# A change to a kernel

A Trainium2 kernel in raw Bass. Each change is traced through the code before it is run; then its result is given, and at the end why.

## The inputs

From the reference program:

~~~python
kernel_name = 'mk_gps_d1_gnn_r8_9af66a'
~~~

The reference program's inputs, by name, type and shape:

~~~text
x: float32 [12500, 256]
src: int32 [200000]
dst: int32 [200000]
edge_weight: float32 [200000]
L0_gnn_W_l: float32 [256, 256]
L0_gnn_b_l: float32 [256]
L0_gnn_W_r: float32 [256, 256]
L0_mix_Wq: float32 [256, 256]
L0_mix_Wk: float32 [256, 256]
L0_mix_Wv: float32 [256, 256]
L0_mix_Wm: float32 [256, 256]
L0_mix_W1: float32 [512, 512]
L0_mix_W2: float32 [512, 256]
L0_mix_g1: float32 [256]
L0_mix_b1: float32 [256]
L0_mix_g2: float32 [256]
L0_mix_b2: float32 [256]
L0_ffn_attention_mask: float32 [8, 1, 1, 512]
L0_ffn_wr: float32 [256, 1]
L0_ffn_br: float32 [1]
L0_ffn_w1: float32 [256, 1024]
L0_ffn_b1: float32 [1024]
L0_ffn_w2: float32 [1024, 256]
L0_ffn_b2: float32 [256]
~~~

## The kernel

This version passes the check below. Parts that the changes do not touch are left out, as marked.

~~~python
import numpy as np
import concourse.bass as bass
from concourse import mybir
from contextlib import ExitStack
f32 = mybir.dt.float32
f16 = mybir.dt.float16
f32r = mybir.dt.float32r
i32 = mybir.dt.int32
ALU = mybir.AluOpType
ACT = mybir.ActivationFunctionType
AX = mybir.AxisListType
P = 128
N, D, E = 12500, 256, 200000
NBLK = -(-N // P)
NPAD = NBLK * P
LASTROWS = N - (NBLK - 1) * P
NSUP = NBLK // 2
SB = 2 * P
TPG = 4
GE = TPG * P
KG, MG = 2, 6
NG = NSUP * (KG + MG)
RING = 6
TAIL = 7
MFULL = NSUP - TAIL
FULLG, RESTE = E // GE, E % GE
CH = -(-NG // P)
LASTC = FULLG - (CH - 1) * P
PADNODE = NPAD - 1
# ... lines 30 to 40 left out
CAND = (1 << DIGIT) - 1
PCH = 14
NPCH = NBLK // PCH
CHALF = (NPCH - NPCH // 2, NPCH // 2)
FSTEPS = -(-NSEL // 2)
FSLOTS = 3
BPB = 7
LNS, LNT = 4, 3
OHN = 4
GPAD = (NG * GE - E) // P
NBATCH = NBLK // BPB
LASTCUT = ((0, 4), (4, BPB))
GROW = 2 * D + 4
# ... lines 54 to 61 stand in the diff
    for i in range(min(unroll, n)):
        body(i, i, 0)
    end = (n - tail) // unroll
    if end > 1:
        with eng.Fori(1, end) as j:
            for s in range(unroll):
                body(j * unroll + s, s, j)
    for i in range(max(end, 1) * unroll, n):
        body(i, i % unroll, i // unroll)
def alone(eng, stood):
    eng.sem_inc(stood, 1)
class Chain:
    def __init__(self, eng, sem):
        self.eng, self.sem, self.base, self.n = eng, sem, 0, 0
# ... lines 76 to 81 left out
def build(nc, x, src, dst, W_l, b_l, W_r, Wq, Wk, Wv, Wm, W1, W2, g1, b1, g2, b2, wr, br, w1, fb1, w2, fb2, out):
    ds = bass.ds
    ctx = ExitStack()
    with ctx:
        def sb(name, shape, dt=f32):
            return ctx.enter_context(nc.sbuf_tensor(name, shape, dt))
        def sem(name):
            return ctx.enter_context(nc.semaphore(name))
        xtab = nc.dram_tensor("xtab", (NPAD, 2 * D), f16, kind="Internal").ap()
        bounds_d = nc.dram_tensor("bounds_d", (CH * P, 2), i32, kind="Internal").ap()
        q_d = nc.dram_tensor("q_d", (NSUP, P, 2 * SB), f32, kind="Internal").ap()
        xt_d = nc.dram_tensor("xt_d", (NSUP, P, 2 * SB), f32, kind="Internal").ap()
        r_d = nc.dram_tensor("r_d", (NPAD, D), f32, kind="Internal").ap()
        lin_d = nc.dram_tensor("lin_d", (NPAD, D), f32, kind="Internal").ap()
        coef_d = nc.dram_tensor("coef_d", (NPAD, GCOEF), f32, kind="Internal").ap()
        def rows(t, i, n=2):
            return t.rearrange("(b p) c -> p b c", p=P)[:, ds(i, n) if not isinstance(i, int) else slice(i, i + n), :]
        def turned(t, i):
            return t[ds(i, 1) if not isinstance(i, int) else slice(i, i + 1), :, :].rearrange("o p c -> p (o c)")
        def flat(v):
            return v.rearrange("p a b -> p (a b)")
        with nc.sbuf_tensor("agg", [P, NBLK, AGW], f32) as agg:
# ... lines 104 to 109 left out
        split_raw = sb("split_raw", [P, NBLK, AGW], f32r)
        gath_raw = sb("gath_raw", [P, RING * TPG * GROW // 2])
        gath = gath_raw[:, :].bitcast(f16).rearrange("p (s c) -> p s c", c=GROW)
        wq_s = sb("wq_s", [P, 2, D])
# ... lines 114 to 119 left out
        dstF = sb("dstF", [P, NG, TPG])
        srcI = sb("srcI", [P, NG, TPG], i32)
# ... lines 122 to 136 left out
        ones = sb("ones", [P, P])
# ... lines 138 to 144 left out
        onehot = sb("onehot", [P, OHN, TPG, P], f16)
        bnd = sb("bnd", [1, NG, 3], i32)
# ... lines 147 to 151 left out
        small_i = sb("small_i", [P, 2 * CH], i32)
# ... lines 153 to 155 left out
        work = sb("work", [P, 7184])
        edges_i = work[:, 0:2 * CH * GE].bitcast(i32).rearrange("p (a c e) -> p a c e", a=2, c=CH)
        edges_f = work[:, 0:2 * CH * GE].rearrange("p (a c e) -> p a c e", a=2, c=CH)
        wlr_n = work[:, 2 * CH * GE:2 * CH * GE + 4 * D].rearrange("p (a n) -> p a n", n=D)
# ... lines 160 to 167 left out
        ps = ctx.enter_context(nc.psum_tensor("ps", [P, 8, 512], f32))
        BA, BB, BC, BD, BE, BF, BG = range(7)
# ... lines 170 to 172 left out
        def bank(b, shape=(2, 256)):
            return part(ps[:, b, :], 0, shape)
        cst = sem("cst")
        stood = sem("stood")
# ... lines 177 to 193 left out
        ln_xn = sem("ln_xn")
        ln_var = sem("ln_var")
        ln_ve_set = sem("ln_ve_set")
        ln_rstd = sem("ln_rstd")
        ln_hi = sem("ln_hi")
        ln_lo = sem("ln_lo")
        ln_tab = sem("ln_tab")
        res_set = sem("res_set")
        ln_out = [sem(f"ln_out{i}") for i in range(LNT)]
        own_dve = sem("own_dve")
        own_act = sem("own_act")
        oh_ready = sem("oh_ready")
# ... lines 206 to 211 stand in the diff
        bnd_step = sem("bnd_step")
        sum_read = sem("sum_read")
        bnd_tab = sem("bnd_tab")
        k_x_in = [sem(f"k_x_in{i}") for i in range(3)]
        k_xn = sem("k_xn")
        k_xT_ps = sem("k_xT_ps")
        k_xnT = sem("k_xnT")
        k_kv_ps = sem("k_kv_ps")
        k_q_ps = sem("k_q_ps")
        k_kmin = sem("k_kmin")
        k_qmin = sem("k_qmin")
        k_kexp = sem("k_kexp")
# ... lines 224 to 230 left out
        q_out = [sem(f"q_out{i}") for i in range(3)]
# ... lines 232 to 295 left out
        ln_t = [gath_raw[:, s * BPB * D:(s + 1) * BPB * D].bitcast(f16).rearrange("p (b c) -> p b c", c=2 * D)
# ... lines 297 to 301 left out
        kx = [part(work, 512 * s, (2, D)) for s in range(3)]
        kxn = part(work, 1536, (2, D))
        kxT = [part(work, 2048 + 512 * s, (2, SB)) for s in range(3)]
        kmin = part(work, 3584, (2, D))
        kk_s = part(work, 4096, (2, D))
        vaug = part(work, 4608, (2, 2, P + 1))
        qmin = part(work, 5136, (2, SB))
        qout = [part(work, 5648 + 512 * s, (2, SB)) for s in range(3)]
        mx = [part(work, 512 * s, (2, D)) for s in range(2)]
        mxT = [part(work, 1024 + 512 * s, (2, SB)) for s in range(2)]
        mq = [part(work, 2048 + 512 * s, (2, SB)) for s in range(2)]
        mmsgT = part(work, 3072, (2, SB))
        mynT = part(work, 3584, (2, SB))
        mmsg = myn = part(work, 4096, (2, D))
        mh1 = part(work, 4608, (4, SB))
        mr = [part(work, 5632 + 512 * s, (2, D)) for s in range(2)]
        gr = [part(work, 512 * s, (2, D)) for s in range(4)]
        glin = [w1_s[:, s, :].rearrange("p (a b) -> p a b", a=2) for s in range(GRING)]
        gma = [part(work, 2048 + 512 * s, (2, D)) for s in range(2)]
        gaT = [part(work, 3072 + 512 * s, (2, SB)) for s in range(2)]
        gbase = [part(gath_raw, 512 * s, (2, D)) for s in range(GRING)]
        gx1 = [part(work, 4096 + 512 * s, (2, D)) for s in range(GXRING)]
        gkeep = gath_raw[:, 512 * GRING:512 * GRING + 2560]
        gmv = part(gkeep, 0, (NBLK, 2))
        gf, gb, gg, gdot, gve, grc = (gkeep[:, 256 + 128 * k:256 + 128 * k + NBLK] for k in range(6))
# ... lines 327 to 332 stand in the diff
        raw_c, raw_n = (work[0:1, a:a + NG - 1] for a in (6480, 5136))
        pool2 = agg[:, :, :].rearrange("p b c -> p (b c)")
        pool2r = split_raw[:, :, :].rearrange("p b c -> p (b c)")
        topk = dstF[:, :, :].rearrange("p g t -> p (g t)")
        s_tab = part(topk, 0, (HALFD, 16))[:, :, 0:CAND]
        s_unit = part(topk, 64, (HALFD, 16))[:, :, 0:CAND]
        s_cand, s_next, s_counts, s_got = (topk[:, a:a + CAND] for a in (128, 144, 160, 176))
        s_found, s_prefix, s_left, s_above = (topk[:, a:a + 1] for a in (192, 193, 194, 195))
        s_key, s_half = (topk[:, a:a + NBLK].bitcast(i32) for a in (300, 400))
        s_hi, s_low, s_over, s_keys = (topk[:, a:a + NBLK] for a in (500, 600, 700, 800))
        s_rk, s_rcol, s_rpos = (topk[:, a:a + NBLK].bitcast(i32) for a in (900, 1000, 1100))
        s_blk, s_lan = (topk[:, a:a + NSEL] for a in (1200, 1264))
        topk16 = srcI[:, :, :].rearrange("p g t -> p (g t)").bitcast(f16)
# ... lines 346 to 350 left out
        sel_idx = pool2[:, 1168:1168 + 2 * NSEL].bitcast(i32).rearrange("p (c k) -> p c k", k=2)
        s_ge = pool2[:, 18432:18432 + NBLK * CAND // 2].bitcast(f16).rearrange("p (b k) -> p b k", k=CAND)
        s_oh, s_is, s_pc = ([pool2[:, a + w * k:a + w * k + PCH * m // 2].bitcast(f16).rearrange("p (b m) -> p b m", b=PCH)
                             for k in range(2)] for a, w, m in ((15360, 1024, P), (17408, 512, NSEL), (18432, 1024, 2 * NSEL)))
        fstg = [pool2[:, 1760 + 4 * k:1764 + 4 * k].bitcast(i32).rearrange("p (c k) -> p c k", k=2) for k in range(FSLOTS)]
# ... lines 356 to 367 left out
        fh_l = part(pool2r, 8192, (HF // P, SB))
        fw1_l = part(pool2r, 10752, (2, HF))
        fw2_l = part(pool2r, 10752 + 2 * HF, (HF // P, D))
        def seg_values(eng, etype, g0, n):
            table = bnd[0:1, :, :].rearrange("o g k -> o (g k)")
            ap = table[0:1, 3 * g0:3 * g0 + 3 * n] if isinstance(g0, int) else table[0:1, ds(g0 * 3, 3 * n)]
            _, v = nc.values_load_multi_w_load_instructions(
                ap, engines=[etype], min_val=0, max_val=NBLK,
                skip_runtime_bounds_check_because="block numbers of node numbers below NPAD")
            return [tuple(v[3 * t:3 * t + 3]) for t in range(n)]
        def k_place(s, j, t):
            return KG * s + t, j
        def m_first(i):
# ... lines 381 to 386 stand in the diff
            if isinstance(i, int):
                return place(m_first(i) + t)
            slot, use = place(KG * NSUP + t)
            return slot, use + i
        tail = list(range(NG - TAIL, NG))
        key_loads = [(wq_s[:, :, :], Wq.rearrange("(k p) n -> p k n", p=P)),
                     (wkv_s[:, :, 0:D], Wk.rearrange("(k p) n -> p k n", p=P)),
                     (wkv_s[:, :, D:2 * D], Wv.rearrange("(k p) n -> p k n", p=P))]
        later_loads = [(wm_s[:, :, :], Wm.rearrange("(k p) n -> p k n", p=P)),
                       (w1_s[:, :, :], W1.rearrange("(k p) n -> p k n", p=P)),
                       (w2_s[:, :, :], W2.rearrange("(k p) n -> p k n", p=P)),
                       (bl_s[:, :], b_l.unsqueeze(0).to_broadcast([P, D])),
                       (g2_s[:, :], g2.unsqueeze(0).to_broadcast([P, D])),
# ... lines 400 to 410 left out
        def _(e):
            def ln_load(m):
                e.dma_start(ln_x[m], rows(x, m * BPB, BPB)).then_inc(ln_x_in[m % LNS], 16)
            def ln_store(m):
                e.wait_ge(ln_lo, m + 1)
                e.dma_start(rows(xtab, m * BPB, BPB), ln_t[m % LNT]).then_inc(ln_out[m % LNT], 16)
            def ln_store_last(m):
                for h, (a, z) in enumerate(LASTCUT):
                    e.wait_ge(ln_lo, m + 1 + h)
                    e.dma_start(rows(xtab, m * BPB + a, z - a), ln_t[m % LNT][:, a:z, :]).then_inc(ln_out[m % LNT], 16)
            ln_load(0)
            ln_load(1)
            for a, t in ((0, src), (1, dst)):
                e.dma_start(edges_i[:, a, 0:CH - 1, :],
                            t[0:(CH - 1) * P * GE].rearrange("(c p e) -> p c e", p=P, e=GE)).then_inc(edges_in, 16)
            e.wait_ge(edges_pad, 2)
            o = (CH - 1) * P * GE
            for a, t in ((0, src), (1, dst)):
                e.dma_start(edges_i[0:LASTC, a, CH - 1, :],
                            t[o:FULLG * GE].rearrange("(p e) -> p e", e=GE)).then_inc(edges_in, 16)
                e.dma_start(edges_i[LASTC:LASTC + 1, a, CH - 1, 0:RESTE],
                            t[FULLG * GE:E].rearrange("(p e) -> p e", p=1)).then_inc(edges_in, 16)
# ... lines 433 to 447 left out
            for i in range(2):
                e.dma_start(kx[i], rows(x, 2 * i)).then_inc(k_x_in[i], 16)
            e.wait_ge(bnd_out, 16)
            e.dma_start(raw_i, bounds_d[0:NG, :].rearrange("(o g) k -> o (g k)", o=1)).then_inc(bnd_in, 16)
            with nc.allow_non_contiguous_dma("a few hundred biases"):
                for to, of in later_loads:
                    e.dma_start(to, of).then_inc(wts_in, 16)
            def k_io(i, s, j):
                if not (isinstance(i, int) and i >= NSUP - 2):
                    if past(i, 1):
                        e.wait_ge(k_xn, i)
                    e.dma_start(kx[(s + 2) % 3], rows(x, 2 * i + 4)).then_inc(k_x_in[(s + 2) % 3], 16)
                e.wait_ge(k_xnT, i + 1)
                e.dma_start(turned(xt_d, i), flat(kxT[s])).then_inc(xt_out[s], 16)
                e.wait_ge(k_Q, i + 1)
                e.dma_start(turned(q_d, i), flat(qout[s])).then_inc(q_out[s], 16)
            steps(e, k_io, NSUP, 3, 2)
            for s in range(3):
                e.wait_ge(q_out[s], 16 * len(range(s, NSUP, 3)))
                e.wait_ge(xt_out[s], 16 * len(range(s, NSUP, 3)))
            e.wait_ge(k_acc, NSUP)
            def m_load(i, s):
                e.dma_start(mx[s], rows(x, 2 * i)).then_inc(m_x_in[s], 16)
                e.dma_start(flat(mq[s]), turned(q_d, i)).then_inc(m_q_in[s], 16)
            def m_load_xT(i, s):
                e.dma_start(flat(mxT[s]), turned(xt_d, i)).then_inc(m_xT_in[s], 16)
            m_load(0, 0)
            m_load_xT(0, 0)
# ... lines 476 to 497 stand in the diff
                s = i % GRING
                e.dma_start(glin[s], rows(lin_d, 2 * i)).then_inc(g_in[s], 16)
                e.dma_start(gr[s], rows(r_d, 2 * i)).then_inc(g_in[s], 16)
            e.wait_ge(l_ps, NSUP)
            e.wait_ge(m_xs, NSUP)
            for k in range(2):
                e.wait_ge(r_out[k], 16 * (GRING // 2))
                e.wait_ge(l_out[k], 16 * (GRING // 2))
            for i in range(GRING):
                g_load(i)
            l_store(NSUP - 1, (NSUP - 1) % 2)
            e.wait_ge(m_r, NSUP)
# ... lines 510 to 536 left out
        def _(e):
            e.memset(edges_i[:, 0, CH - 1, :], 0).then_inc(edges_pad, 1)
            e.memset(edges_i[:, 1, CH - 1, :], PADNODE).then_inc(edges_pad, 1)
            e.memset(ones[:, :], 1.0).then_inc(cst, 1)
# ... lines 541 to 544 left out
            e.affine_select(out=tri[:, :], in_=ones[:, :], compare_op=ALU.is_gt, fill=0.0,
                            base=0, pattern=[[1, P]], channel_multiplier=-1).then_inc(cst, 1)
            hm = headm[:, :].rearrange("p (h d) -> p h d", d=DH)
            e.affine_select(out=hm, in_=ones[:, :].rearrange("p (h d) -> p h d", d=DH), compare_op=ALU.is_ge, fill=0.0,
# ... lines 549 to 552 left out
            e.affine_select(out=lastvalid[:, :], in_=ones[:, 0:1], compare_op=ALU.is_gt, fill=0.0,
# ... lines 554 to 560 left out
            e.wait_ge(edges_in, 96)
            for a in range(2):
                e.tensor_copy(edges_f[:, a, :, :], edges_i[:, a, :, :]).then_inc(edges_cast, 1)
            for m in range(NBATCH):
                e.wait_ge(ln_lo, m + 1 if m < NBATCH - 1 else m + len(LASTCUT))
                end = (m + 1) * BPB * D if m < NBATCH - 1 else NBLK * AGW
                e.memset(allsums[:, m * BPB * D:end], 0.0).then_inc(agg_zero, 1)
            e.wait_ge(src_ev, CH)
            ln_sent(e, NBATCH)
            e.memset(gath[:, :, 2 * D:2 * D + 1], 1.0).then_inc(ones_set, 1)
            for g in range(NG):
                s = g % RING
                if g >= RING:
# ... lines 574 to 580 stand in the diff
                        in_offset=bass.IndirectOffsetOnAxis(ap=srcI[:, g, t:t + 1], axis=0)
                    ).then_inc(rows_in[s], 16)
            e.wait_ge(s_idx, 1)
            for s in range(GRING):
                e.wait_ge(base_out[s], 16 * len(range(s, NSUP, GRING)))
            e.wait_ge(coef_out, 16)
            def f_gather(i, s, n):
                c = sel_idx[:, ds(2 * i, n), :] if not isinstance(i, int) else sel_idx[:, 2 * i:2 * i + n, :]
                e.tensor_copy(fstg[s][:, 0:n, :], c).then_inc(fstage[s], 1)
            def f_io(i, s, j):
                end = isinstance(i, int) and i == FSTEPS - 1
                n, r = (1, LASTSEL) if end else (2, P)
                if past(i, FSLOTS):
                    e.wait_ge(f_out[s], 32 * j)
                    alone(e, stood)
                f_gather(i, s, n)
                e.wait_ge(fstage[s], j + 1)
                alone(e, stood)
# ... lines 599 to 607 left out
            def scatter(i, s, n, r):
                e.wait_ge(f_o, i + 1)
                alone(e, stood)
# ... lines 611 to 614 left out
            steps(e, f_io, FSTEPS, FSLOTS, 2)
# ... lines 616 to 618 left out
        def _(e):
# ... lines 620 to 629 left out
            def ln_stats(m):
# ... lines 631 to 635 left out
                alone(e, stood)
# ... lines 637 to 656 left out
            def dst_chunk(c):
                n = min(P, NG - c * P)
                e.wait_ge(tr_ps, CH + c + 1)
                v.tensor_copy(dstF[:, c * P:c * P + n, :],
                              bank((CH + c) % 8, (TPG, P)).rearrange("p t g -> p g t")[:, 0:n, :]).then_inc(tr_ev, 1)
# ... lines 662 to 691 left out
            for k in range(2):
                v.memset(ps[:, BG + k, 0:AGW], 0.0).then_inc(seg_added, 1)
            v.tensor_copy(ps[:, BF, 0:P], iotaf[:, :]).then_inc(iota_ps, 1)
# ... lines 695 to 698 left out
            tab.link(v.tensor_tensor(raw_c, lo[:, 1:NG], hi[:, 0:NG - 1], ALU.is_ge))
            tab.link(v.scalar_tensor_tensor(out=raw_n, in0=hi[:, 0:NG - 1], scalar=1.0, in1=lo[:, 1:NG],
                                            op0=ALU.add, op1=ALU.subtract))
            tab.link(v.tensor_tensor(raw_n, raw_n, raw_c, ALU.mult))
            tab.link(v.tensor_tensor(bnd[:, 1:NG, 1], raw_n, lo[:, 1:NG], ALU.add))
            tab.link(v.scalar_tensor_tensor(out=raw_n, in0=hi[:, 0:NG - 1], scalar=float(NBLK), in1=raw_c,
                                            op0=ALU.subtract, op1=ALU.mult))
            tab.link(v.tensor_scalar(bnd[:, 1:NG, 0], raw_n, float(NBLK), None, ALU.add))
# ... lines 707 to 712 left out
            def one_hot(g, b, p, columns):
                e.wait_ge(seg_done, p + 1)
                c = dsts[:, g * TPG:(g + 1) * TPG] if isinstance(g, int) else dsts[:, ds(g * TPG, TPG)]
                shape = [P, TPG, P]
                v.scalar_tensor_tensor(out=onehots[:, ds(p % OHN * TPG, TPG), :],
                                       in0=ps[:, columns:columns + 1, 0:P].to_broadcast(shape),
                                       scalar=blkbase[:, ds(b, 1)], in1=c.unsqueeze(2).to_broadcast(shape),
                                       op0=ALU.add, op1=ALU.is_equal).then_inc(oh_ready, 1)
            def add_before():
                b, k, p = e.snap(before), e.snap(full), e.snap(since)
                e.wait_ge(seg_done, p + OHN)
                own_sum = ps[:, ds(BG + k % 2, 1), 0:AGW]
                v.tensor_tensor(agg[:, ds(b, 1), :], agg[:, ds(b, 1), :], own_sum, ALU.add).then_inc(sum_read, 1)
                e.wait_ge(sum_read, k + 1)
                v.tensor_scalar(own_sum, nought[:, :].unsqueeze(1).to_broadcast([P, 1, AGW]), 1.0, None, ALU.mult).then_inc(seg_added, 1)
                e.reg_add(full, full, 1)
            def seg(g, columns, first, more, end):
                p = e.snap(pair)
                one_hot(g, first, p, columns)
                e.reg_add(pair, pair, 1)
                with e.If(more < end):
                    with e.Fori(more, end) as b:
                        q = e.snap(pair)
                        one_hot(g, b, q, columns)
                        add_before()
                        e.reg_mov(before, held)
                        e.reg_mov(held, b)
                        e.reg_mov(since, q)
                        e.reg_add(pair, pair, 1)
            opening = seg_values(e, mybir.EngineType.DVE, 0, 1)[0][0]
            e.reg_mov(held, opening)
            e.reg_mov(before, opening)
            def k_body(i, s, j):
                spans = seg_values(e, mybir.EngineType.DVE, KG * i, KG)
                seg(KG * i, BF, *spans[0])
                e.wait_ge(k_kv_ps, i + 1)
                v.tensor_scalar(kmin, bank(BC), 0.0, None, ALU.min).then_inc(k_kmin, 1)
                seg(KG * i + 1, BF, *spans[1])
# ... lines 751 to 758 left out
                if past(i, 3):
                    e.wait_ge(q_out[s], 16 * j)
                v.scalar_tensor_tensor(out=qout[s], in0=bank(BB), scalar=0.0, in1=qmin,
                                       op0=ALU.max, op1=ALU.add).then_inc(k_Q, 1)
            steps(e, k_body, NSUP, 3)
            e.wait_ge(k_acc, NSUP)
            v.tensor_copy(ps[:, BA, 0:P], iotaf[:, :]).then_inc(iota_ps, 1)
            e.wait_ge(iota_ps, 2)
            for c in range(2):
                a = ps[:, BE, c * (P + 1):c * (P + 1) + P]
                v.scalar_tensor_tensor(out=kvbd[c], in0=a, scalar=1.0 / N, in1=headm[:, :],
                                       op0=ALU.mult, op1=ALU.mult)
                last = v.tensor_copy(small[:, 42 + c:43 + c], ps[:, BE, c * (P + 1) + P:(c + 1) * (P + 1)])
# ... lines 772 to 777 left out
            def norm_stats(src, k, var_sem, base):
                own.at(base)
                for u in range(2):
                    last = v.bn_stats(ln_st[k][:, u, :], src[:, u, :])
                own.link(last)
                alone(e, stood)
# ... lines 784 to 803 left out
            def m_body(i, s, j):
                g0 = m_first(i)
                spans = seg_values(e, mybir.EngineType.DVE, g0, m_groups(i))
                ch = own_m + 10 * i - (10 if past(i, 2) else 5 if past(i, 1) else 0)
                seg(g0, BA, *spans[0])
# ... lines 809 to 814 left out
                for c in range(2):
                    a = c * (2 * P + HPC)
                    last = v.tensor_scalar(mden[:, :].rearrange("p (u c h) -> p u c h", u=2, c=2)[:, :, c, :],
                                           ps[:, BB:BC + 1, a:a + HPC], ATT_EPS, 1.0 / N, ALU.add, ALU.mult)
# ... lines 819 to 821 left out
                v.tensor_tensor(heads(mmsg), heads(ps[:, BB:BC + 1, HPC:HPC + D]),
                                mden[:, :].rearrange("p (u h) -> p u h", u=2).unsqueeze(3).to_broadcast([P, 2, HEADS, DH]),
                                ALU.mult).then_inc(m_msg, 1)
                seg(g0 + 1, BA, *spans[1])
# ... lines 826 to 829 left out
                for t in range(2, 4):
                    seg(g0 + t, BA, *spans[t])
                e.wait_ge(m_y_ps, i + 1)
                norm_stats(bank(BC), 0, m_v1, ch)
                seg(g0 + 4, BA, *spans[4])
                if past(i, 1):
                    l_even(i - 1, 1 - s, j - 1 + s)
                for t in range(5, m_groups(i)):
                    seg(g0 + t, BA, *spans[t])
            steps(e, m_body, MFULL, 2)
            for i in range(MFULL, NSUP):
                m_body(i, i % 2, i // 2)
            last_two = [(i, own_m + 10 * NSUP - 10 + 5 * k) for k, i in enumerate((NSUP - 2, NSUP - 1))]
            for t, g in enumerate(tail):
                seg(g, BA, *seg_values(e, mybir.EngineType.DVE, g, 1)[0])
# ... lines 845 to 853 left out
            e.wait_ge(grp_used, NG)
# ... lines 855 to 871 left out
            v.tensor_copy(ones16, ones[:, :])
# ... lines 873 to 926 left out
            bits = s_hi.bitcast(i32)
# ... lines 928 to 938 left out
            def search(keys, first):
                v.memset(s_prefix, 0.0)
                own.link(v.tensor_copy(s_cand, s_tab[:, 0, :]))
                for r in range(HALFD):
                    n = first + r
# ... lines 944 to 952 left out
                    own.link(v.tensor_reduce(s_counts, part(ps[:, BA, :], 0, (PCH, CAND)).rearrange("p b k -> p k b"),
# ... lines 954 to 971 left out
            def ranked(n):
                e.wait_ge(s_tot, n)
                v.tensor_copy(s_held, ps[0:NBLK, BB, 0:P]).then_inc(s_cnt, 1)
                e.wait_ge(s_tot, n + 1)
            ranked(NDIG + 1)
            own.link(v.tensor_scalar(s_left, ps[:, BA, 0:1], -1.0, float(KK), ALU.mult, ALU.add))
            own.link(v.scalar_tensor_tensor(out=s_ties, in0=ps[:, BC, 0:NBLK], scalar=s_left, in1=s_eq,
# ... lines 979 to 981 left out
            own.link(v.scalar_tensor_tensor(out=s_rk, in0=s_sel, scalar=-8192.0, in1=ps[:, BC, 0:NBLK],
# ... lines 983 to 999 left out
            own.link(v.tensor_scalar(s_blk, ps[:, BD, NSEL:2 * NSEL], float(P), None, ALU.mult))
            v.tensor_scalar(s_lan, ps[:, BD, 0:NSEL], float(NBLK), None, ALU.mult)
            own.link(v.tensor_tensor(sel_idx[:, :, 0], s_blk, ps[:, BD, 0:NSEL], ALU.add))
            v.tensor_tensor(sel_idx[:, :, 1], s_lan, ps[:, BD, NSEL:2 * NSEL], ALU.add).then_inc(s_idx, 1)
# ... lines 1004 to 1011 left out
            def f_norm(i, s, j):
                n = 1 if isinstance(i, int) and i == FSTEPS - 1 else 2
# ... lines 1014 to 1020 left out
            def f_body(i, s, j):
                n = 1 if isinstance(i, int) and i == FSTEPS - 1 else 2
                if not (isinstance(i, int) and i == FSTEPS - 1):
# ... lines 1024 to 1028 left out
                if not (isinstance(i, int) and i == FSTEPS - 1):
# ... lines 1030 to 1041 left out
            steps(e, f_body, FSTEPS, FSLOTS, 2)
        @block.scalar
        def _(e):
            a = nc.scalar
            own = Chain(e, own_act)
            def src_chunk(c):
                n = min(P, NG - c * P)
                e.wait_ge(tr_ps, c + 1)
                a.activation(srcI[:, c * P:c * P + n, :],
                             bank(c % 8, (TPG, P)).rearrange("p t g -> p g t")[:, 0:n, :], ACT.Copy).then_inc(src_ev, 1)
# ... lines 1052 to 1059 left out
            def ln_high(m, p, z, n):
                e.wait_ge(ln_xn, n)
                a.activation(ln_t[m % LNT][:, p:z, 0:D], ln_x[m][:, p:z, :], ACT.Copy).then_inc(ln_hi, 1)
# ... lines 1063 to 1078 left out
            for to, of in key_loads:
                e.dma_start(to, of).then_inc(wts_k, 16)
            e.wait_ge(tr_ps, 2 * CH + 2)
            def xn_of(to, of, i, done):
                for u in range(2):
                    k = 2 * i + u
                    c = slice(k, k + 1) if isinstance(k, int) else ds(k, 1)
                    last = a.activation(to[:, u, :], of[:, u, :], ACT.Identity, bias=nmr[:, c], scale=rstd[:, c])
# ... lines 1087 to 1091 left out
            a.activation(kxT[0], bank(BA), ACT.Copy).then_inc(k_xnT, 1)
            def k_body(i, s, j):
                more = not (isinstance(i, int) and i == NSUP - 1)
                s1 = (s + 1) % 3
                if more:
# ... lines 1097 to 1104 left out
                for u in range(2):
                    last = a.activation(vaug[:, u, :, 0:P], bank(BD)[:, u, :].rearrange("p (c n) -> p c n", c=2),
                                        ACT.Copy)
                if not more:
                    for c in range(2):
                        last = a.activation(vaug[:, 1, c, P:P + 1], lastvalid[:, :], ACT.Copy)
                last.then_inc(k_v, 1)
                if more:
# ... lines 1113 to 1116 left out
                    a.activation(kxT[s1], bank(BA), ACT.Copy).then_inc(k_xnT, 1)
                e.wait_ge(k_qmin, i + 1)
                a.activation(qmin, qmin, ACT.Exp).then_inc(k_qexp, 1)
            steps(e, k_body, NSUP, 3)
# ... lines 1121 to 1126 left out
            def m_normed(to, of, k, base, done):
                own.at(base)
                own.link(a.activation(ln_f2[k], ln_c2[k], ACT.Sqrt))
                for u in range(2):
                    last = a.activation(ln_b2[k][:, u:u + 1], ln_ng[k][:, u:u + 1], ACT.Copy,
                                        scale=ln_f2[k][:, u:u + 1])
                own.link(last)
                for u in range(2):
                    last = a.activation(to[:, u, :], of[:, u, :], ACT.Identity,
# ... lines 1136 to 1140 left out
            def m_body(i, s, j):
# ... lines 1142 to 1146 left out
                a.activation(mmsgT, bank(BB), ACT.Copy).then_inc(m_msgT, 1)
                e.wait_ge(m_v1, i + 1)
                m_normed(myn, bank(BC), 0, 4 * i - (2 if past(i, 1) else 0), m_yn)
                e.wait_ge(m_yT_ps, i + 1)
                for c in range(2):
                    last = a.activation(mynT[:, c, :], bank(BB)[:, c, :], ACT.Identity,
                                        bias=b1_s[:, c:c + 1], scale=g1_s[:, c:c + 1])
                last.then_inc(m_ynT, 1)
                e.wait_ge(m_x_in[s], 16 * j + 16)
                if past(i, 2):
                    e.wait_ge(r_out[s], 16 * j)
                for u in range(2):
                    k = 2 * i + u
# ... lines 1160 to 1165 stand in the diff
            m_norm2(NSUP - 1, 4 * NSUP - 2)
            def g_means(i, s):
                for u in range(2):
                    c = ds(2 * i + u, 1) if not isinstance(i, int) else slice(2 * i + u, 2 * i + u + 1)
                    last = a.activation(gma[s][:, u, :], agg[:, c, 0:D], ACT.Copy, scale=rcnt[:, c])
                last.then_inc(g_ma, 1)
            def g_turned(i, s):
                e.wait_ge(g_T_ps, i + 1)
                if i >= 2:
                    e.wait_ge(g_ps, i - 1)
                a.activation(gaT[s], bank(G_T[s]), ACT.Copy).then_inc(g_aT, 1)
            def g_root(q):
                b = slice(4 * q, min(4 * q + 4, NBLK))
# ... lines 1179 to 1209 left out
            a.activation(fw1_h, fw1_s, ACT.Copy).then_inc(f_wh, 1)
            a.activation(fw2_h, fw2_s, ACT.Copy).then_inc(f_wh, 1)
            for c in range(NPCH):
# ... lines 1213 to 1215 left out
                a.activation(s_pc[c % 2][:, :, 0:NSEL], s_is[c % 2], ACT.Copy, scale=pcol[:, 0:1]).then_inc(s_lane, 1)
            def f_copy(i, s):
# ... lines 1218 to 1220 left out
                a.activation(f_xh[s], bank(BA), ACT.Copy).then_inc(f_xT_h, 1)
            f_copy(0, 0)
            def f_high(i, h):
                e.wait_ge(f_g, 4 * i + h + 1)
                a.activation(fh_h[:, 2 * h:2 * h + 2, :], fh[:, 2 * h:2 * h + 2, :], ACT.Copy).then_inc(f_hh, 1)
            def f_body(i, s, j):
# ... lines 1227 to 1235 left out
                if not (isinstance(i, int) and i == FSTEPS - 1):
                    f_copy(i + 1, (s + 1) % FSLOTS)
            steps(e, f_body, FSTEPS, FSLOTS, 2)
        @block.tensor
        def _(e):
# ... lines 1241 to 1247 left out
            for k in range(2 * CH):
                for q in range(TPG):
                    last = t.transpose(bank(k % 8, (TPG, P))[:, q, :], edges_f[:, k // CH, k % CH, q * P:(q + 1) * P],
                                       ident[:, :])
                last.then_inc(tr_ps, 1)
            e.wait_ge(wlr_in, 32)
            e.wait_ge(src_ev, CH)
            for k in range(2):
                for i_ in range(2):
                    for o_ in range(2):
                        last = t.transpose(bank(k)[:, i_, o_ * P:(o_ + 1) * P],
                                           wlr_n[:, 2 * k + o_, i_ * P:(i_ + 1) * P], ident[:, :])
                last.then_inc(tr_ps, 1)
            e.wait_ge(wts_k, 16 * len(key_loads))
            e.wait_ge(tr_ev, CH + 2)
            def transposes(b, of):
                for u in range(2):
# ... lines 1265 to 1284 stand in the diff
                    e.reg_add(full, full, 1)
                e.reg_add(behind, full, -1)
                e.reg_alu(full, behind, 0, op=ALU.max)
                one = gath[:, TPG * slot, 2 * D:2 * D + 1]
                k = e.snap(full)
                t.matmul(ps[0:1, ds(BG + k % 2, 1), USED_AT:USED_AT + 1], one, one, start=False, stop=True,
                         skip_group_check=True).then_inc(grp_used, 1)
            e.wait_ge(bnd_tab, 1)
            e.wait_ge(ones_set, 1)
            e.wait_ge(agg_zero, NBATCH)
            t.matmul(ps[:, BE, 0:2 * (P + 1)], agg[:, 0, 0:P], agg[:, 1:3, 0:P + 1], start=True, stop=False,
                     skip_group_check=True)
            e.wait_ge(k_xn, 1)
            transposes(BA, kxn).then_inc(k_xT_ps, 1)
            def k_sums(i, end):
                e.wait_ge(k_K, i + 1)
                e.wait_ge(k_v, i + 1)
                for u in range(2):
                    for c in range(2):
                        last = t.matmul(ps[:, BE, c * (P + 1):(c + 1) * (P + 1)], kk_s[:, u, c * P:(c + 1) * P],
                                        vaug[:, u, c, :], start=False, stop=end and u == 1 and c == 1,
                                        skip_group_check=True)
                last.then_inc(k_acc, 1)
            def k_body(i, s, j):
                more = not (isinstance(i, int) and i == NSUP - 1)
# ... lines 1310 to 1321 left out
                spans = seg_values(e, mybir.EngineType.PE, KG * i, KG)
                seg(*k_place(s, j, 0), *spans[0])
                if more:
                    e.wait_ge(k_xn, i + 2)
                    transposes(BA, kxn).then_inc(k_xT_ps, 1)
                if past(i, 1):
                    e.wait_ge(k_Q, i)
                for o_ in range(2):
                    for c in range(2):
                        last = t.matmul(bank(BB)[:, o_, :], wq_s[:, c, o_ * P:(o_ + 1) * P], kxT[s][:, c, :],
                                        start=c == 0, stop=c == 1)
                last.then_inc(k_q_ps, 1)
                seg(*k_place(s, j, 1), *spans[1])
            steps(e, k_body, NSUP, 3)
# ... lines 1336 to 1341 stand in the diff
                    if h == 0:
                        e.wait_ge(l_ev, i)
                e.wait_ge(m_xT_in[s], 16 * j + 16)
                for o_ in (2 * h, 2 * h + 1):
                    for c in range(4):
                        last = t.matmul(bank(BD + h)[:, o_ % 2, :], w1_s[:, c, o_ * P:(o_ + 1) * P],
                                        (mxT[s] if c < 2 else mynT)[:, c % 2, :], start=c == 0, stop=c == 3)
                last.then_inc(m_h1_ps, 1)
            def m_mlp_out(i):
                e.wait_ge(m_h1, 2 * i + 2)
                if past(i, 1):
                    e.wait_ge(m_r, i)
                for u in range(2):
# ... lines 1355 to 1361 left out
                    for c in range(2):
                        last = t.matmul(bank(BD)[:, u, :], mxT[s][:, c, u * P:(u + 1) * P], wrT[:, c, :],
                                        start=c == 0, stop=c == 1)
                last.then_inc(l_ps, 1)
            def m_body(i, s, j):
                e.wait_ge(m_q_in[s], 16 * j + 16)
                if past(i, 1):
                    e.wait_ge(m_ynT, i)
                    e.wait_ge(m_yn, i)
                for u in range(2):
                    for c in range(2):
                        last = t.matmul(ps[:, BB + u, c * (P + HPC):(c + 1) * (P + HPC)], mq[s][:, c, u * P:(u + 1) * P],
                                        kvk[:, c, :], start=True, stop=True)
# ... lines 1375 to 1390 stand in the diff
                        last = t.matmul(bank(BC)[:, u, :], mmsgT[:, c, u * P:(u + 1) * P], wm_s[:, c, :],
                                        start=c == 0, stop=c == 1)
# ... lines 1393 to 1412 stand in the diff
                if k == 1:
                    l_product(i, i % 2)
                if k == 2:
                    m_mlp_out(i)
            def g_turn(i):
                e.wait_ge(g_ma, i + 1)
                if i >= 2:
                    e.wait_ge(g_aT, i - 1)
                transposes(G_T[i % 2], gma[i % 2]).then_inc(g_T_ps, 1)
            def g_linear(i):
                to = bank(GP[i % GBANKS])
                e.wait_ge(g_in[i % GRING], 32 * (i // GRING) + 32)
                if i >= GBANKS:
# ... lines 1426 to 1442 left out
            for r in range(NDIG):
                for c in range(NPCH):
                    if c in (0, CHALF[0]):
                        e.wait_ge(s_cnt, 2 * r + 1 + (c > 0))
                    last = t.matmul(ps[:, BA, 0:PCH * CAND], ones16, flat(s_ge[:, c * PCH:(c + 1) * PCH, :]),
                                    start=c == 0, stop=c == NPCH - 1)
                last.then_inc(s_tot, 1)
            def rank_of(of, n):
                t.matmul(ps[0:NBLK, BB, 0:P], of, ones16, start=True, stop=True).then_inc(s_tot, 1)
                t.matmul(ps[:, BC, 0:NBLK], tri16, of, start=True, stop=False)
                e.wait_ge(s_cnt, n)
                t.matmul(ps[:, BC, 0:NBLK], s_held, tri16[0:NBLK, 0:NBLK], start=False, stop=True).then_inc(s_tot, 1)
            e.wait_ge(s_cnt, 2 * NDIG + 1)
            t.matmul(ps[:, BA, 0:1], ones[:, :], s_above, start=True, stop=True)
# ... lines 1457 to 1459 left out
            for c in range(NPCH):
                e.wait_ge(s_a, c + 1)
                e.wait_ge(s_lane, c + 1)
                for k in range(PCH):
                    last = t.matmul(ps[:, BD, 0:2 * NSEL], s_oh[c % 2][:, k, :], s_pc[c % 2][:, k, :],
# ... lines 1465 to 1482 left out
            def f_body(i, s, j):
                end = isinstance(i, int) and i == FSTEPS - 1
                n = 1 if end else 2
# ... lines 1486 to 1496 left out
                if not end:
                    k = 1 if isinstance(i, int) and i == FSTEPS - 2 else 2
# ... lines 1499 to 1508 left out
            steps(e, f_body, FSTEPS, FSLOTS, 2)
_INS = {"x": "x", "src": "src", "dst": "dst", "W_l": "L0_gnn_W_l", "b_l": "L0_gnn_b_l", "W_r": "L0_gnn_W_r",
# ... lines 1511 to 1514 left out
def kernel(**inputs):
# ... lines 1516 to 1519 left out
    for name, key in _INS.items():
        a = np.ascontiguousarray(inputs[key])
        if name == "x":
            padded = np.zeros((NPAD, D), a.dtype)
            padded[:N] = a
            a = padded
        arrays[f"{name}_in"] = a
        args[name] = nc.dram_tensor(f"{name}_in", a.shape, mybir.dt.from_np(a.dtype), kind="ExternalInput").ap()
    args["out"] = nc.dram_tensor("out_rows", (NPAD, D), f32, kind="ExternalOutput").ap()
# ... lines 1529 to 1531 left out
~~~

## The check

Each version is built for the chip and then run in the instruction-level simulator with its race detector on. The run must end, and the outputs must be finite and agree with the reference within bounds. A version can fail by a data race, a semaphore race, a deadlock, NaN or inf, wrong values, a read of memory that it has not written, or a refusal by the build. The simulator fills memory that was never written with NaN and refuses most reads of bytes that still belong to an earlier tile.

## Change 1, to the kernel above

~~~diff
--- before.py
+++ after.py
@@ -54,8 +54,12 @@
 GRING, GXRING, GBANKS = 4, 5, 4
 GCOEF = 4
 AGW = D + 1
+ROWB = 16
+ROWPARTS = 4
+LONE = list(range(1, MFULL // 2))
+LONEG = [KG * NSUP + MG * (2 * j + 1) + MG - 1 for j in LONE]
 assert NBLK % 2 == 0 and NSEL % 2 == 1 and NBLK % BPB == 0 and NBLK % PCH == 0 and NG * GE >= E and NG <= CH * P
-assert 0 < LASTC < P and KG * 3 == RING and MG == RING and MFULL % 2 == 0
+assert ROWPARTS * ROWB * 2 == P and (LONEG[-1] + 1) * GE <= E and 0 < LASTC < P and KG * 3 == RING and MG == RING and MFULL % 2 == 0
 def past(i, k):
     return not isinstance(i, int) or i >= k
 def steps(eng, body, n, unroll, tail=0):
@@ -206,6 +210,9 @@
         seg_done = sem("seg_done")
         seg_added = sem("seg_added")
         grp_used = sem("grp_used")
+        lone_in = sem("lone_in")
+        lone_idx = sem("lone_idx")
+        lone_one = sem("lone_one")
         rows_in = [sem(f"rows_in{i}") for i in range(RING)]
         ones_set = sem("ones_set")
         iota_ps = sem("iota_ps")
@@ -327,6 +334,8 @@
         gcoef = part(gkeep, 1024, (NBLK, GCOEF))
         gsum = gkeep[:, 1500:1501]
         gjunk = part(gkeep, 1536, (2, D))
+        lone = work[:, 6656:6656 + GROW // 2].bitcast(f16)
+        lone_i = wq_s[0:1, 0, 0:P].bitcast(i32)
         llin = [part(wkv_s[:, :, :].rearrange("p k n -> p (k n)"), 512 * s, (2, D)) for s in range(2)]
         raw_i = work[0:1, 3584:3584 + 2 * NG].bitcast(i32)
         raw_f = work[0:1, 5648:5648 + 2 * NG].rearrange("o (g k) -> o g k", k=2)
@@ -381,6 +390,10 @@
             return KG * NSUP + MG * i - (max(0, i - MFULL) if isinstance(i, int) else 0)
         def m_groups(i):
             return MG - 1 if isinstance(i, int) and i >= MFULL else MG
+        def lone_group(j):
+            return KG * NSUP + MG * (2 * j + 1) + MG - 1
+        def lent_at(g):
+            return len([o for o in LONEG if o <= g and o % RING == g % RING])
         def place(g):
             return g % RING, g // RING
         def m_place(i, t):
@@ -476,22 +489,52 @@
             def l_store(i, s):
                 e.wait_ge(l_ev, i + 1)
                 e.dma_start(rows(lin_d, 2 * i), llin[s]).then_inc(l_out[s], 16)
+            def lone_list(j):
+                o = lone_group(j) * GE + (TPG - 1) * P
+                of = src[o:o + P] if isinstance(j, int) else src[ds(o, P)]
+                e.dma_start(lone_i, of.rearrange("(o e) -> o e", o=1)).then_inc(lone_idx, 16)
+            def lone_rows(j, part):
+                if part == 0:
+                    e.wait_ge(lone_idx, 16 * j)
+                    e.wait_ge(grp_used, lone_group(j - 1) + 1)
+                _, v = nc.values_load_multi_w_load_instructions(
+                    lone_i[:, part * ROWB:(part + 1) * ROWB], engines=[mybir.EngineType.SP], min_val=0, max_val=NPAD - 1,
+                    skip_runtime_bounds_check_because="node numbers below the count of nodes")
+                for k in range(ROWB):
+                    a = part * ROWB + k
+                    e.dma_start(lone[a:a + 1, 0:2 * D], xtab[ds(v[k], 1), :]).then_inc(lone_in, 16)
             def m_io(i, s, j):
-                if not (isinstance(i, int) and i == NSUP - 1):
+                by_row = not isinstance(i, int)
+                last = isinstance(i, int) and i == NSUP - 1
+                if not last:
                     if past(i, 1):
                         e.wait_ge(m_xs, i)
                         e.wait_ge(m_nd_ps, i)
                     m_load(i + 1, 1 - s)
+                if by_row:
+                    lone_rows(j, ROWPARTS * s)
                 if past(i, 2):
                     e.wait_ge(m_r, i - 1)
                     e.dma_start(rows(r_d, 2 * i - 4), mr[s]).then_inc(r_out[s], 16)
-                if not (isinstance(i, int) and i == NSUP - 1):
+                if by_row:
+                    lone_rows(j, ROWPARTS * s + 1)
+                if not last:
                     if past(i, 1):
                         e.wait_ge(l_ps, i)
                     m_load_xT(i + 1, 1 - s)
+                if by_row:
+                    lone_rows(j, ROWPARTS * s + 2)
                 if past(i, 1):
                     l_store(i - 1, 1 - s)
-            steps(e, m_io, NSUP, 2)
+                if by_row:
+                    lone_rows(j, ROWPARTS * s + 3)
+                if isinstance(i, int) and i == 1:
+                    lone_list(1)
+                if by_row and s == 1:
+                    lone_list(j + 1)
+            steps(e, m_io, MFULL, 2)
+            for i in range(MFULL, NSUP):
+                m_io(i, i % 2, i // 2)
             e.wait_ge(m_r, NSUP - 1)
             e.dma_start(rows(r_d, 2 * NSUP - 4), mr[(NSUP - 2) % 2]).then_inc(r_out[(NSUP - 2) % 2], 16)
             def g_load(i):
@@ -574,7 +617,7 @@
                     e.wait_ge(grp_used, g - RING + 1)
                     alone(e, stood)
                 for t in range(TPG):
-                    if g * TPG + t >= NG * TPG - GPAD:
+                    if g * TPG + t >= NG * TPG - GPAD or g in LONEG and t == TPG - 1:
                         continue
                     e.indirect_dma_start(
                         out=gath[:, TPG * s + t, 0:2 * D], out_offset=None, in_=xtab[:, :],
@@ -1160,6 +1203,8 @@
                     c = slice(k, k + 1) if isinstance(k, int) else ds(k, 1)
                     last = a.activation(mr[s][:, u, :], mx[s][:, u, :], ACT.Identity, bias=res_b[:, c], scale=res_s[:, c])
                 last.then_inc(m_xs, 1)
+            e.wait_ge(q_out[2], 16 * len(range(2, NSUP, 3)))
+            a.activation(lone[:, 2 * D:2 * D + 1], ones[:, 0:1], ACT.Copy).then_inc(lone_one, 1)
             steps(e, m_body, NSUP, 2)
             m_norm2(NSUP - 2, 4 * NSUP - 4)
             m_relu(NSUP - 1)
@@ -1265,20 +1310,22 @@
                     for c in range(2):
                         last = t.transpose(bank(b)[:, c, u * P:(u + 1) * P], of[:, u, c * P:(c + 1) * P], ident[:, :])
                 return last
-            def seg(slot, use, first, more, end):
+            def seg(slot, use, first, more, end, lent=0, row=None):
                 padded = max(0, (use * RING + slot + 1) * TPG - (NG * TPG - GPAD)) if isinstance(use, int) else 0
-                landed = 16 * TPG * use + 16 * (TPG - min(TPG, padded))
+                landed = 16 * TPG * use + 16 * (TPG - min(TPG, padded)) - 16 * lent
                 with e.Fori(more, end + 1):
                     p, k = e.snap(pair), e.snap(full)
                     e.wait_ge(rows_in[slot], landed)
+                    if row is not None:
+                        e.wait_ge(lone_in, 16 * P * row)
                     e.wait_ge(oh_ready, p + 1)
                     e.wait_ge(seg_added, k + 1)
                     for q in range(TPG):
                         oh = onehot[:, ds(p % OHN, 1), q, :]
-                        r = TPG * slot + q
-                        t.matmul(ps[:, ds(BG + k % 2, 1), 0:D], oh, gath[:, r, 0:D], start=False, stop=False,
+                        of = lone if row is not None and q == TPG - 1 else gath[:, TPG * slot + q, :]
+                        t.matmul(ps[:, ds(BG + k % 2, 1), 0:D], oh, of[:, 0:D], start=False, stop=False,
                                  skip_group_check=True)
-                        last = t.matmul(ps[:, ds(BG + k % 2, 1), 0:AGW], oh, gath[:, r, D:2 * D + 1], start=False,
+                        last = t.matmul(ps[:, ds(BG + k % 2, 1), 0:AGW], oh, of[:, D:2 * D + 1], start=False,
                                         stop=q == TPG - 1, skip_group_check=True)
                     last.then_inc(seg_done, 1)
                     e.reg_add(pair, pair, 1)
@@ -1336,6 +1383,14 @@
             k_sums(NSUP - 1, True)
             e.wait_ge(kvbd_set, 2)
             e.wait_ge(wts_in, 16 * len(later_loads))
+            def m_seg(i, s, j, t, span):
+                slot, use = m_place(i, t)
+                if isinstance(i, int):
+                    seg(slot, use, *span, lent_at(m_first(i) + t))
+                elif t == MG - 1:
+                    seg(slot, use, *span, j - 1 + s, j if s else None)
+                else:
+                    seg(slot, use, *span)
             def m_hidden(i, s, j, h):
                 if past(i, 1):
                     e.wait_ge(m_h1, 2 * i - 1 + h)
@@ -1375,16 +1430,16 @@
                 last.then_inc(m_nd_ps, 1)
                 g0 = m_first(i)
                 spans = seg_values(e, mybir.EngineType.PE, g0, 1)
-                seg(*m_place(i, 0), *spans[0])
+                m_seg(i, s, j, 0, spans[0])
                 if past(i, 1):
                     m_hidden(i - 1, 1 - s, j - 1 + s, 0)
                 spans += seg_values(e, mybir.EngineType.PE, g0 + 1, m_groups(i) - 1)
-                seg(*m_place(i, 1), *spans[1])
+                m_seg(i, s, j, 1, spans[1])
                 if past(i, 1):
                     m_hidden(i - 1, 1 - s, j - 1 + s, 1)
                 e.wait_ge(m_msg, i + 1)
                 transposes(BB, mmsg).then_inc(m_msgT_ps, 1)
-                seg(*m_place(i, 2), *spans[2])
+                m_seg(i, s, j, 2, spans[2])
                 e.wait_ge(m_msgT, i + 1)
                 for u in range(2):
                     for c in range(2):
@@ -1393,20 +1448,21 @@
                 last.then_inc(m_y_ps, 1)
                 if past(i, 1):
                     l_product(i - 1, 1 - s)
-                seg(*m_place(i, 3), *spans[3])
+                m_seg(i, s, j, 3, spans[3])
                 if past(i, 1):
                     m_mlp_out(i - 1)
-                seg(*m_place(i, 4), *spans[4])
+                m_seg(i, s, j, 4, spans[4])
                 e.wait_ge(m_yn, i + 1)
                 transposes(BB, myn).then_inc(m_yT_ps, 1)
                 for k in range(5, m_groups(i)):
-                    seg(*m_place(i, k), *spans[k])
+                    m_seg(i, s, j, k, spans[k])
+            e.wait_ge(lone_one, 1)
             steps(e, m_body, MFULL, 2)
             for i in range(MFULL, NSUP):
                 m_body(i, i % 2, i // 2)
             i = NSUP - 1
             for k, g in enumerate(tail):
-                seg(*place(g), *seg_values(e, mybir.EngineType.PE, g, 1)[0])
+                seg(*place(g), *seg_values(e, mybir.EngineType.PE, g, 1)[0], lent_at(g))
                 if k < 2:
                     e.wait_ge(m_ynT, NSUP)
                     m_hidden(i, i % 2, i // 2, k)
~~~

### Trace

1. Hunks in order.
 - Constants: ROWB 16, ROWPARTS 4, LONE 1..20, LONEG, a wider assert.
 - Semaphores lone_in, lone_idx, lone_one.
 - `lone` aliases work words 6656..6914; `lone_i` aliases wq_s partition 0, words 0..128.
 - Helpers lone_group and lent_at.
 - SP: lone_list, lone_rows, m_io with four row parts; steps over MFULL, then static bodies.
 - GpSimd: skips the t=3 gather of lone groups.
 - ScalarE: waits for q_out[2], writes the ones column, increments lone_one.
 - PE: seg gains lent and row; m_seg replaces the direct calls; tail uses lent_at; a lone_one wait is added.

2. Constants. NBLK=98, NSUP=49, NG=392, MFULL=42, GPAD=5. lone_group(j) = 98+6(2j+1)+5 = 109+12j, so 121 for j=1 and 349 for j=20. The assert holds: 4·16·2=128, and 350·512=179200 ≤ 200000. `steps(…, MFULL, 2)` gives static i=0,1, then Fori(1,21), so i=2..41 with j=1..20. The static remainder is 42..48, so every item 0..48 is still handled once.

3. Does the PE slot match? At t=5, place(103) gives slot 1, use 17. For i=3 the use is 20, and 121 = 20·6+1. For i=41 the use is 58, and 349 = 58·6+1. Every lone group sits in slot 1.

4. Is the rows_in[1] threshold right? At i=2 (g=115, s=0, j=1), lent=0 and the count is full. At i=3, lent=1: 64·20+64-16=1328, while GpSimd has issued 20 full groups plus three DMAs, 1280+48=1328. At i=4 (g=127, j=2, s=0), lent=1, equal to the skips so far. At i=41, lent=20. Static bodies and the tail use lent_at, which gives 20 for slot 1 and 0 for other slots. Dynamic t≠5 never lands in slot 1, because six consecutive groups fill six slots. The counts agree exactly.

5. Are the right edges fetched? `edges_i` is laid out "(c p e) -> p c e"; the transposes place src[g·512+q·128+lane] in srcI[lane,g,q]. lone_list reads from lone_group(j)·512+384 for 128 elements, the q=3 run. Row a goes to lone partition a through `lone[a:a+1, 0:2 * D]`, 512 f16 elements against an xtab row of 512. Parts are 4s..4s+3 for s=0,1, eight parts of 16 rows, so all 128. Same values, same lane.

6. lone_idx: lone_list(1) runs in static i=1 and lone_list(j+1) at dynamic s=1. For trip j, exactly 16·j has been issued when `e.wait_ge(lone_idx, 16 * j)` is met, so no later increment can fill it. Overwriting lone_i: lone_list(j+1) is issued after part 7 has loaded its registers and used them in its DMAs on the same sequencer. The final lone_list(21) reads from 361·512+384=185216, within E.

7. lone_in: 128 DMAs of 16 per trip, 2048·j. Can trip j+1 fill the count of trip j? Part 0 of j+1 first waits `grp_used >= lone_group(j)+1`; the increment follows PE's lone matmuls, after PE's lone_in wait. The Trainium skill's tensor page says matmuls complete in program order, so this also protects lone from overwrite. For j=1 the wait is 110, group 109. The last value is 40960; the Trainium skill does not give a semaphore maximum.

8. Does the new SP wait make a cycle? In m_io(2j), SP waits for group lone_group(j-1), the last of PE body 2j-1. That body needs q of item 2j-1 (loaded in m_io(2j-2)), xT of item 2j-2 (loaded in m_io(2j-3)), and the rows of trip j-1, issued by the end of m_io(2j-1). ScalarE's r_out wait for item 2j-1 needs the store of item 2j-3, issued in m_io(2j-1). Nothing depends on an SP instruction behind the new wait.

9. Other direction: PE body 2j+1, t=5, waits for all parts. Part 6 stands behind `e.wait_ge(l_ps, i)`, supplied by l_product(i-1) between seg 2 and seg 3 of that same body, before t=5. Part 7 stands behind l_store(i-1), which waits l_ev ≥ i. DVE calls l_even(i-1) after seg(g0+4), before its t=5 one-hot, and add_before there concerns earlier pairs only. `m_r >= i-1` concerns item i-2, whose mlp_out was in body i-1. All are reached while PE stands at t=5.

10. Bytes of lone. qout[1] is 6160..6672 and qout[2] is 6672..7184, so both overlap. SP waits all q_out before the m phase, so row DMAs to words 6656..6912 follow those readers. ScalarE writes f16 element 512, word 6912, which lies only in qout[2]; it waits q_out[2] ≥ 16·16=256, the final count. raw_c (6480..6871) predates k_body. mr and gx1 both end at 6656. The row DMA ends at element 511, disjoint from the ones element. PE waits `lone_one` before m_body.

11. Reading ones on ScalarE: memset is on GpSimd before lastvalid, which ScalarE already consumed in k_body; the exact cst wait is left out. ScalarE's q_out wait comes after its whole k_body, and SP's k_io needs nothing later from it, so no cycle.

12. wq_s as lone_i: PE's last wq_s reads precede k_q_ps, then k_Q, then q_out, which SP awaits before lone_list(1). A reuse in the g or f phase would meet the unawaited lone_list(21); alias lines 356 to 367 are left out and no printed line reuses wq_s.

13. xtab read by SP: the stores are awaited by GpSimd through ln_sent, then rows_in, PE, grp_used, then SP. Ordered before the first row read.

14. Operands: `of[:, D:2D+1]` is 257 f16 columns, all written; the onehot is f16 too. Loading 16 registers at once is below the 18 that DVE loads per m_body. The parameter `part` shadows the helper only inside lone_rows, which never calls it. Static SP bodies 42..48 have by_row false and keep every old wait.

15. Weighing: the riskiest new access is the row DMA overwriting lone between trips, closed by `e.wait_ge(grp_used, lone_group(j - 1) + 1)`. Residual doubt lies in a hidden reuse of wq_s, semaphore limits and SP register use. The printed lines point to a pass.

Verdict before the run: it passes the check (chance of passing: 77 in 100).

### Result

The version failed with a semaphore race.

~~~text
SemaphoreRace: The program ends on core 0 but no engine of the core is ordered after these semaphore increments. Wait for each on core 0 before the program ends (a plain Pool drain also waits for Pool's own DMAs):
  semaphore $140 lone_idx: SP (I-1273) (incremented it to 336)
~~~

## Why change 1 failed

Another version passed the same check. Against the failing version (the hunks that bear on the fault; 4 others are left out):

~~~diff
--- before.py
+++ after.py
@@ -533,6 +535,7 @@
                 if by_row and s == 1:
                     lone_list(j + 1)
             steps(e, m_io, MFULL, 2)
+            e.wait_ge(lone_idx, 16 * (MFULL // 2))
             for i in range(MFULL, NSUP):
                 m_io(i, i % 2, i // 2)
             e.wait_ge(m_r, NSUP - 1)
~~~

The program ends with one DMA increment that nothing waits for. `lone_list(1)` runs in the static item 1, and `lone_list(j + 1)` runs in every dynamic trip with `s == 1`. `steps(e, m_io, MFULL, 2)` with MFULL = 42 gives j = 1 to 20. That makes 21 lists and 21·16 = 336, the value the message prints for `lone_idx`.

The only wait is `e.wait_ge(lone_idx, 16 * j)`, which reaches at most 320. The static items 42 to 48 have `by_row` false, so the list fetched by `lone_list(21)` is never read and its completion is never awaited. The rule comes from the message: some engine must be ordered after each DMA increment before the program ends.

The repair adds `e.wait_ge(lone_idx, 16 * (MFULL // 2))` after the loop, which is 336. This orders the last DMA, its write to `wq_s` included, before what SP does next. It cures the missing order, while the needless fetch stays.

Harm on a chip is not run and unclear. The read stays inside `src` (185216 + 128 ≤ 200000), no printed line reads the bytes afterwards, and much work follows the DMA. Yet no wait on its semaphore shows that it has landed.

The trace in hindsight. Steps 6 and 12 held the fault and passed over it. Step 6 computed the final call, "The final lone_list(21) reads from 361·512+384=185216, within E", and checked only its bounds. Step 12 even called it "the unawaited lone_list(21)" but asked only whether a later phase reuses `wq_s`.

It was assumed that a completion with no reader needs no wait. Setting increments against waits would have shown the gap: 21 calls give 336, while `e.wait_ge(lone_idx, 16 * j)` stops at j = 20, which is 320.

The kernel's own habit also pointed there. After the k phase, SP waits for the full counts of `q_out` and `xt_out`. For `lone_in` the last wait equals the last increment, 40960. Step 7 computed that value but weighed it only against a semaphore maximum, and the trace compared increments with waits at the program's end for neither semaphore. The slot, threshold and overlap arithmetic of steps 2 to 5 and 10 recounts correctly, save that step 4's "gives 20 for slot 1" does not hold for the static bodies 0 and 1, where `lent_at` gives 0; their thresholds are right all the same. Step 15's doubts, hidden reuse, semaphore limits and SP registers, left the missing final wait out.

To carry over. When a loop prefetches for the next trip, compare each semaphore's total increments with its highest wait. Some engine must still be ordered after the increment of a last prefetch that no trip consumes before the program ends under this checker, for instance by a wait or, for one of Pool's own DMAs, by a plain Pool drain that waits for it.
